# A change to a kernel

A Trainium2 kernel in raw Bass. Each change is traced through the code before it is run; then its result is given, and at the end why.

## The inputs

The reference program's inputs, by name, type and shape:

~~~text
x: float32 [8, 256, 1024]
condB_coeff: float32 [8]
itok_B_2_6: int32 [8]
mask_Bx4096x4096_ik1: int32 [8, 1024, 1024]
L0_cond_W: float32 [1024, 1024]
L0_cond_b: float32 [1024]
L1_cond_W_gate: float32 [2752, 1024]
L1_cond_W_up: float32 [2752, 1024]
L1_cond_W_down: float32 [1024, 2752]
L1_cond_A_gate: float32 [1, 16, 16, 1024]
L1_cond_B_gate: float32 [1, 16, 2752, 16]
L1_cond_A_up: float32 [1, 16, 16, 1024]
L1_cond_B_up: float32 [1, 16, 2752, 16]
L1_cond_A_down: float32 [1, 16, 16, 2752]
L1_cond_B_down: float32 [1, 16, 1024, 16]
~~~

## The kernel

This version passes the check below. Lines that stand in the diff are not repeated here, as marked.

~~~python
from contextlib import ExitStack
import numpy as np
import concourse.bass as bass
from concourse import mybir
P = 128
B, S, H, F, ADAPTERS, RANK = 8, 256, 1024, 2752, 16, 16
LORA_SCALE = 0.5
BLOCKS, PAIR = 4, 2
# ... lines 9 to 14 stand in the diff
S0 = HT * PAIR
GU_AT, DN_AT, _at = [], [], S0
for _n in SEGS:
    GU_AT.append(_at)
    DN_AT.append(_at + 2 * _n)
# ... lines 20 to 25 stand in the diff
    f32, f32r, i32 = mybir.dt.float32, mybir.dt.float32r, mybir.dt.int32
    ACT, ALU = mybir.ActivationFunctionType, mybir.AluOpType
    ds = bass.ds
    def row(t, i):
        if isinstance(i, int):
            return t[:, i, :]
# ... lines 32 to 37 stand in the diff
        def sb(name, shape, dt):
            return ctx.enter_context(nc.sbuf_tensor(name, shape, dt))
        def ps(name):
            return ctx.enter_context(nc.psum_tensor(name, [P, T], f32))
        def sem(name):
            return ctx.enter_context(nc.semaphore(name))
        def sems(name, n):
            return [sem(f"{name}{i}") for i in range(n)]
        raw = sb("raw", [P, RING, H], f32)
        raw_i = raw[:, :, :].bitcast(i32)
        hi = sb("hi", [P, RING, H], f32r)
        lo = sb("lo", [P, RING, H], f32r)
        w_in = sb("w_in", [P, 2, H], f32)
        xh = sb("xh", [P, HT, T], f32r)
        xl = sb("xl", [P, HT, T], f32r)
        x1 = sb("x1", [P, HT, T], f32)
        x1h = sb("x1h", [P, HT, T], f32r)
        x1l = sb("x1l", [P, HT, T], f32r)
        acth = sb("acth", [P, max(SEGS), T], f32r)
        actl = sb("actl", [P, max(SEGS), T], f32r)
        work = sb("work", [P, 2, T], f32)
        stage = sb("stage", [P, 2, T], f32)
        b_in = sb("b_in", [COPIES * R2, 2, max(SEGS) * P], f32)
        bd_in = sb("bd_in", [COPIES * R2, H], f32)
        b_w = sb("b_w", [COPIES * R2, RING, P], f32r)
        a_in = sb("a_in", [P, 2 * PAIR, HT, RANK], f32)
        a_w = sb("a_w", [P, HT, 4 * R2], f32r)
        ad_in = sb("ad_in", [P, PAIR, max(SEGS), RANK], f32)
        ad_w = sb("ad_w", [P, max(SEGS), 2 * R2], f32r)
        t_gate = sb("t_gate", [COPIES * R2, T], f32r)
        t_up = sb("t_up", [COPIES * R2, T], f32r)
        t_down = sb("t_down", [COPIES * R2, T], f32r)
        own_sb = sb("own_sb", [2 * R2, T], f32)
        ident_sb = sb("ident_sb", [P, P], f32)
        bias_sb = sb("bias_sb", [P, HT], f32)
        coeff_sb = sb("coeff_sb", [P, B], f32)
        coeff2 = sb("coeff2", [P, B], f32)
        ncoeff = sb("ncoeff", [P, B], f32)
        silu_warm = sb("silu_warm", [P, 1], f32)
        idx_sb = sb("idx_sb", [1, B], i32)
        gate_ps = [ps("gate_ps0"), ps("gate_ps1")]
        up_ps = [ps("up_ps0"), ps("up_ps1")]
        down_ps = [ps("down_ps0"), ps("down_ps1")]
        ta_ps = ps("ta_ps")
        td_ps = ps("td_ps")
        consts_in = sem("consts_in")
        idx_in = sem("idx_in")
        coeffs_ready = sem("coeffs_ready")
        x_in = sems("x_in", 2)
        xh_ready = sems("xh_ready", 2)
        xl_ready = sems("xl_ready", 2)
        w_loaded = sems("w_loaded", 2)
        w_ident = sems("w_ident", 2)
        raw_loaded = sems("raw_loaded", RING)
        sign_ready = sems("sign_ready", RING)
        wc_ready = sems("wc_ready", RING)
        hi_ready = sems("hi_ready", RING)
        lo_ready = sems("lo_ready", RING)
        chunk_used = sems("chunk_used", RING)
        x1h_ready = sems("x1h_ready", 2)
        x1l_ready = sem("x1l_ready")
        a_loaded = sem("a_loaded")
        ah_ready = sem("ah_ready")
        al_ready = sem("al_ready")
        ad_loaded = sem("ad_loaded")
        adh_ready = sem("adh_ready")
        adl_ready = sem("adl_ready")
        b_loaded = sem("b_loaded")
        bd_loaded = sem("bd_loaded")
        t_done = sem("t_done")
        t_low = sem("t_low")
# ... lines 109 to 114 stand in the diff
        acth_ready = sem("acth_ready")
        act_ready = sem("act_ready")
        down_read = sems("down_read", 2)
        out_stored = sems("out_stored", 2)
        block = ctx.enter_context(nc.Block())
        @block.sync
        def _(sp):
            def met():
                sp.wait_ge(idx_in, 16)
            def load_x(blk, k, acts=0):
                met()
                sp.wait_ge(xl_ready[k % 2], (HT // 2) * blk + k // 2)
                if not isinstance(acts, int):
                    sp.wait_ge(act_ready, acts)
                sp.dma_start(work[:, k % 2, :], x[ds(blk * HT + k, 1), :, :].rearrange("a p n -> p (a n)")
                             ).then_inc(x_in[k % 2], 16)
            def load_chunk(blk, at, it, u, src):
                met()
                sp.wait_ge(lo_ready[u], turn(blk, at, it))
                sp.dma_start(raw[:, u, 0:src.shape[-1]], src).then_inc(raw_loaded[u], 16)
            def load_stage0(blk, it, u):
                if u % 2 == 0:
                    o, par = 2 * it + u // 2, u // 2
                    met()
                    sp.wait_ge(wc_ready[u + 1], (HT // 2) * blk + it)
                    sp.dma_start(w_in[:, par, :], w0[ds(o, 1), :, :].rearrange("a p n -> p (a n)")
                                 ).then_inc(w_loaded[par], 16)
                c = S0 * blk + 4 * it + u
                met()
                sp.wait_ge(lo_ready[u], turn(blk, 0, it))
                sp.dma_start(raw_i[:, u, :], mask[ds(c, 1), :, :].rearrange("a p n -> p (a n)")
                             ).then_inc(raw_loaded[u], 16)
            def load_a_down(seg, adapter):
                for b in range(PAIR):
                    src = a_down[ds(adapter[b], 1), :, SEG_AT[seg] * RANK:(SEG_AT[seg] + SEGS[seg]) * RANK]
                    sp.dma_start(ad_in[:, b, 0:SEGS[seg], :].rearrange("p k r -> p (k r)"),
                                 src.rearrange("a p n -> p (a n)")).then_inc(ad_loaded, 16)
            def load_b_gu(seg, adapter):
                lo_f, n = SEG_AT[seg] * P, SEGS[seg] * P
                for q in range(COPIES):
                    for b in range(PAIR):
                        r = q * R2 + b * RANK
                        sp.dma_start(b_in[r:r + RANK, :, 0:n],
                                     b_gu[ds(adapter[b], 1), :, :, lo_f:lo_f + n].rearrange("a r g n -> (a r) g n")
                                     ).then_inc(b_loaded, 16)
            sp.dma_start(idx_sb[:, :], idx).then_inc(idx_in, 16)
# ... lines 161 to 171 stand in the diff
            sp.wait_ge(idx_in, 16)
            with sp.Fori(0, BLOCKS) as blk:
                adapter = [sp.value_load(idx_sb[0:1, ds(PAIR * blk + b, 1)], min_val=0, max_val=ADAPTERS - 1)
                           for b in range(PAIR)]
                for m, a in enumerate((a_gate, a_up)):
                    for b in range(PAIR):
                        sp.dma_start(a_in[:, PAIR * m + b, :, :].rearrange("p k r -> p (k r)"),
                                     a[ds(adapter[b], 1), :, :].rearrange("a p n -> p (a n)")).then_inc(a_loaded, 16)
                load_a_down(0, adapter)
                load_b_gu(0, adapter)
                with sp.Fori(1, S0 // RING) as it:
                    for u in range(RING):
                        load_stage0(blk, it, u)
                for q in range(COPIES):
                    for b in range(PAIR):
                        r = q * R2 + b * RANK
                        sp.dma_start(bd_in[r:r + RANK, :],
# ... lines 189 to 199 stand in the diff
                            load_chunk(blk, DN_AT[seg], it, u,
                                       wd[ds(4 * it + u, 1), :, cols].rearrange("a p n -> p (a n)"))
                    if seg + 1 < len(SEGS):
                        load_a_down(seg + 1, adapter)
                        load_b_gu(seg + 1, adapter)
                with sp.If(blk < BLOCKS - 1):
                    after = next_block(blk)
                    load_x(after, 0, acts=FT * blk + FT)
                    load_x(after, 1)
                    for u in range(RING):
                        load_stage0(after, 0, u)
                        load_x(after, 2 + u)
                    load_x(after, 6)
                    load_x(after, 7)
        @block.scalar
        def _(act):
            def copy(o, i):
# ... lines 217 to 225 stand in the diff
                act.wait_ge(raw_loaded[u], 16 * (turn(blk, 0, it) + 1))
                nc.scalar.activation(raw[:, u, :], raw_i[:, u, :], ACT.Identity, bias=ncoeff[:, ds(b, 1)],
                                     scale=coeff2[:, ds(b, 1)]).then_inc(sign_ready[u], 1)
            def split_stage0(blk, it, u):
                act.wait_ge(wc_ready[u], (S0 // RING) * blk + it + 1)
                act.wait_ge(chunk_used[u], turn(blk, 0, it))
                copy(hi[:, u, :], raw[:, u, :]).then_inc(hi_ready[u], 1)
            def split_gu(blk, seg, it, u):
                f = 2 * it + u // 2
                met()
# ... lines 236 to 242 stand in the diff
                act.wait_ge(chunk_used[u], turn(blk, DN_AT[seg], it))
                if seg == len(SEGS) - 1:
                    h = 4 * it + u
                    copy(b_w[:, u, :], bd_in[:, ds(h * P, P)])
                act.wait_ge(raw_loaded[u], 16 * (turn(blk, DN_AT[seg], it) + 1))
                copy(hi[:, u, 0:n], raw[:, u, 0:n]).then_inc(hi_ready[u], 1)
            def finish_x1(blk, it, u):
                if u % 2 == 0:
                    return
                o, par = 2 * it + u // 2, u // 2
                met()
                act.wait_ge(chunk_used[u], turn(blk, 0, it) + 1)
                nc.scalar.activation(row(x1, o), gate_ps[par][:, :], ACT.Identity, bias=bias_sb[:, ds(o, 1)])
                nc.scalar.activation(row(x1h, o), gate_ps[par][:, :], ACT.Identity, bias=bias_sb[:, ds(o, 1)]
                                     ).then_inc(x1h_ready[par], 1)
            def form_t(blk, which, src, rows, parts):
                act.wait_ge(t_done, 2 * blk + which + 1)
                for par in range(2):
                    act.wait_ge(out_stored[par], 16 * (HT // 2) * blk)
# ... lines 262 to 277 stand in the diff
            with act.Fori(0, BLOCKS) as blk:
                def stage0_step(it, u):
                    if u == RING - 1:
                        act.wait_ge(raw_loaded[0], 16 * (turn(blk, 0, it + 2) + 1))
                    finish_x1(blk, it, u)
                    form_sign(blk, it + 1 + (u + 1) // RING, (u + 1) % RING)
                    split_stage0(blk, it + 1, u)
                with act.Fori(0, S0 // RING - 2) as it:
                    for u in range(RING):
                        stage0_step(it, u)
                it = S0 // RING - 2
                for u in range(RING - 1):
                    stage0_step(it, u)
                finish_x1(blk, it, RING - 1)
                split_stage0(blk, it + 1, RING - 1)
                act.wait_ge(a_loaded, 16 * 2 * PAIR * (blk + 1))
                copy(a_w[:, :, 0:2 * R2].rearrange("p k (m r) -> p k m r", r=RANK),
                     a_in[:, :, :, :].rearrange("p m k r -> p k m r")).then_inc(ah_ready, 1)
                for u in range(RING):
                    if u == 0:
                        act.wait_ge(b_loaded, 16 * COPIES * PAIR * (len(SEGS) * blk + 1))
                    finish_x1(blk, S0 // RING - 1, u)
                    split_gu(blk, 0, 0, u)
                form_t(blk, 0, ta_ps, 2 * R2, [(t_gate, 0), (t_up, R2)])
                for seg, n in enumerate(SEGS):
                    def finish_act(it, u, then):
# ... lines 304 to 316 stand in the diff
                    copy(ad_w[:, 0:n, 0:R2].rearrange("p k (b r) -> p k b r", r=RANK),
                         ad_in[:, :, 0:n, :].rearrange("p b k r -> p k b r")).then_inc(adh_ready, 1)
                    if seg == len(SEGS) - 1:
                        act.wait_ge(bd_loaded, 16 * COPIES * PAIR * (blk + 1))
                    for u in range(RING):
                        finish_act(2 * n // RING - 1, u, lambda: split_down(blk, seg, 0, u))
                    if seg < len(SEGS) - 1:
                        for u in range(RING):
                            split_down(blk, seg, 1, u)
                        act.wait_ge(b_loaded, 16 * COPIES * PAIR * (len(SEGS) * blk + seg + 2))
                        for u in range(RING):
                            split_gu(blk, seg + 1, 0, u)
                    else:
                        form_t(blk, 1, td_ps, R2, [(t_down, 0)])
                        def store(h):
                            par = h % 2
                            act.wait_ge(down_read[par], (3 * HT // 2) * blk + HT + h // 2 + 1)
                            act.dma_start(out[ds(HT * blk + h, 1), :, :].rearrange("a p n -> p (a n)"),
                                          stage[:, par, :]).then_inc(out_stored[par], 16)
# ... lines 336 to 348 stand in the diff
                                split_stage0(after, 0, u)
                            store(RING + u)
            for par in range(2):
                act.wait_ge(out_stored[par], 16 * (HT // 2) * BLOCKS)
        @block.vector
        def _(dve):
            def sub(o, a, b):
# ... lines 356 to 364 stand in the diff
                if u % 2 == 0:
                    dve.wait_ge(w_loaded[par], 16 * (n + 1))
                    tile = w_in[:, par, ds(o * P, P)]
                    add(tile, tile, ident_sb[:, :]).then_inc(w_ident[par], 1)
                    dve.wait_ge(w_ident[par], n + 1)
                dve.wait_ge(sign_ready[u], n + 1)
                add(raw[:, u, :], raw[:, u, :], w_in[:, par, :]).then_inc(wc_ready[u], 1)
            def split_stage0(blk, it, u):
                dve.wait_ge(hi_ready[u], turn(blk, 0, it) + 1)
                sub(lo[:, u, :], raw[:, u, :], hi[:, u, :]).then_inc(lo_ready[u], 1)
            def split_gu(blk, seg, it, u):
                f = 2 * it + u // 2
# ... lines 377 to 383 stand in the diff
                if seg == len(SEGS) - 1:
                    h = 4 * it + u
                    q = slice(R2, 2 * R2)
                    sub(b_w[q, u, :], bd_in[q, ds(h * P, P)], b_w[q, u, :])
                sub(lo[:, u, 0:n], raw[:, u, 0:n], hi[:, u, 0:n]).then_inc(lo_ready[u], 1)
            def finish_x1(blk, it, u):
                if u % 2 == 0:
                    return
                o, par = 2 * it + u // 2, u // 2
                dve.wait_ge(x1h_ready[par], (HT // 2) * blk + it + 1)
                sub(row(x1l, o), row(x1, o), row(x1h, o)).then_inc(x1l_ready, 1)
            def form_t(blk, which, src, rows, parts):
                n = 2 * blk + which + 1
                dve.wait_ge(t_low, n)
                t = stage[0:rows, 1, :]
# ... lines 399 to 416 stand in the diff
            dve.wait_ge(consts_in, 16 * 4)
            with dve.Fori(0, BLOCKS) as blk:
                def stage0_step(it, u):
                    finish_x1(blk, it, u)
                    form_matrix(blk, it + 1 + (u + 1) // RING, (u + 1) % RING)
                    split_stage0(blk, it + 1, u)
                with dve.Fori(0, S0 // RING - 2) as it:
                    for u in range(RING):
                        stage0_step(it, u)
                it = S0 // RING - 2
                for u in range(RING - 1):
                    stage0_step(it, u)
                finish_x1(blk, it, RING - 1)
                split_stage0(blk, it + 1, RING - 1)
                dve.wait_ge(ah_ready, blk + 1)
                sub(a_w[:, :, 2 * R2:4 * R2].rearrange("p k (m r) -> p k m r", r=RANK),
                    a_in[:, :, :, :].rearrange("p m k r -> p k m r"),
                    a_w[:, :, 0:2 * R2].rearrange("p k (m r) -> p k m r", r=RANK)).then_inc(al_ready, 1)
                for u in range(RING):
                    finish_x1(blk, S0 // RING - 1, u)
                    split_gu(blk, 0, 0, u)
                form_t(blk, 0, ta_ps, 2 * R2, [(t_gate, 0), (t_up, R2)])
                for seg, n in enumerate(SEGS):
                    def finish_act(it, u, then):
                        if u % 2 == 0:
                            return then()
                        f, par = 2 * it + u // 2, u // 2
# ... lines 444 to 455 stand in the diff
                    sub(ad_w[:, 0:n, R2:2 * R2].rearrange("p k (b r) -> p k b r", r=RANK),
                        ad_in[:, :, 0:n, :].rearrange("p b k r -> p k b r"),
                        ad_w[:, 0:n, 0:R2].rearrange("p k (b r) -> p k b r", r=RANK)).then_inc(adl_ready, 1)
                    for u in range(RING):
                        finish_act(2 * n // RING - 1, u, lambda: split_down(blk, seg, 0, u))
                    def finish_down(h):
                        par = h % 2
                        dve.wait_ge(chunk_used[h % RING], turn(blk, DN_AT[seg], h // RING) + 1)
                        if seg:
                            dve.wait_ge(down_read[par], (3 * HT // 2) * blk + (HT // 2) * (seg - 1) + h // 2 + 1)
                        if seg < len(SEGS) - 1:
                            dst = x1[:, h, :]
                        else:
                            dve.wait_ge(out_stored[par], 16 * ((HT // 2) * blk + h // 2))
                            dst = stage[:, par, :]
                        add(dst, x1[:, h, :], down_ps[par][:, :]).then_inc(down_read[par], 1)
                    if seg < len(SEGS) - 1:
                        for u in range(RING):
                            finish_down(u)
                            split_down(blk, seg, 1, u)
                        for u in range(RING):
                            finish_down(RING + u)
                            split_gu(blk, seg + 1, 0, u)
                    else:
                        form_t(blk, 1, td_ps, R2, [(t_down, 0)])
                        more = blk < BLOCKS - 1
# ... lines 482 to 493 stand in the diff
                                split_stage0(blk + 1, 0, u)
        @block.tensor
        def _(pe):
            mm = nc.tensor.matmul
# ... lines 498 to 504 stand in the diff
                if last:
                    end.then_inc(chunk_used[u], 1)
            with pe.Fori(0, BLOCKS) as blk:
                with pe.Fori(0, S0 // RING) as it:
                    for par in range(2):
                        pe.wait_ge(xl_ready[par], (HT // 2) * (blk + 1))
                    for u in range(RING):
                        b, par = u % 2, u // 2
                        if b == 0:
                            pe.wait_ge(x1h_ready[par], (HT // 2) * blk + it)
                        pe.wait_ge(lo_ready[u], turn(blk, 0, it) + 1)
                        cols = slice(b * S, (b + 1) * S)
                        for k in range(HT):
                            three(gate_ps[par][:, cols], u, k, xh[:, k, cols], xl[:, k, cols], k == 0, k == HT - 1)
                pe.wait_ge(al_ready, blk + 1)
                for k in range(HT):
                    if k == 0 or k == HT - 1:
                        pe.wait_ge(x1l_ready, HT * blk + (HT if k else HT - 1))
                    mm(ta_ps[:, :], a_w[:, k, :], x1h[:, k, :], start=k == 0, stop=False)
# ... lines 524 to 547 stand in the diff
                        for u in range(RING):
                            par = u % 2
                            pe.wait_ge(down_read[par], (3 * HT // 2) * blk + (HT // 2) * seg + 2 * it + u // 2)
                            pe.wait_ge(lo_ready[u], turn(blk, DN_AT[seg], it) + 1)
# ... lines 552 to 578 stand in the diff
        "mask": mask.reshape(BLOCKS, PAIR, HT, P, HT, P).transpose(0, 4, 1, 3, 2, 5).reshape(BLOCKS * S0, P, H),
        "coeff": np.broadcast_to(np.asarray(condB_coeff), (P, B)),
# ... lines 581 to 587 stand in the diff
        "idx": np.asarray(itok_B_2_6).reshape(1, B),
        "ident": np.eye(P, dtype=np.float32),
        "own": np.where(rows[:, None] == cols[None, :], np.float32(LORA_SCALE), np.float32(0)),
    }
    arrays = {f"in_{k}": np.ascontiguousarray(v) for k, v in arrays.items()}
    nc = bacc.Bacc("TRN2", target_bir_lowering=False, num_devices=1)
    args = [nc.dram_tensor(k, v.shape, mybir.dt.from_np(v.dtype), kind="ExternalInput").ap() for k, v in arrays.items()]
    args.append(nc.dram_tensor("out", (BLOCKS * HT, P, T), mybir.dt.float32, kind="ExternalOutput").ap())
    build(nc, *args)
    got = run_bass_kernel_spmd(nc, [arrays], core_ids=[0]).results[0]["out"]
    return got.reshape(BLOCKS, H, T).transpose(0, 2, 1).reshape(B, S, H)
~~~

## The check

Each version is built for the chip and then run in the instruction-level simulator with its race detector on. The run must end, and the outputs must be finite and agree with the reference within bounds. A version can fail by a data race, a semaphore race, a deadlock, NaN or inf, wrong values, a read of memory that it has not written, or a refusal by the build. The simulator fills memory that was never written with NaN and refuses most reads of bytes that still belong to an earlier tile. The race detector takes semaphore waits and drains, with what follows from them, as order. Queue order serves between TensorE's matmuls and transposes, except in the row-tile case below; on another engine it does not order a compute instruction's write after an earlier compute instruction's read, whatever the distance. It also counts as data races, when nothing orders them, two engines on one PSUM bank and 32-partition quadrant, reads included; two matmuls from different row tiles of one tiling mode into one bank and quadrant; and two Pool instructions in which different Q7 cores both read or both write the same 16 partitions, the cores being counted from each operand's start partition. A wait on an engine's compute instruction covers its earlier compute instructions. Most reads of SBUF or PSUM bytes last written under another tensor's name are refused, padding included.

## Change 1, to the kernel above

~~~diff
--- before.py
+++ after.py
@@ -9,6 +9,8 @@
 T = PAIR * S
 HT = H // P
 FT = -(-F // P)
+HALF = F % P
+assert 2 * HALF == P
 SEGS = [8, 8, 6]
 SEG_AT = [0, 8, 16]
 RING = 4
@@ -20,6 +22,7 @@
     _at += 2 * _n + HT
 CHUNKS = _at
 TURNS = CHUNKS // RING
+X_SPLIT = [[0, 1], [2], [3], [4], [5], [6], [7], []]
 R2 = PAIR * RANK
 COPIES = 3
 def build(nc, x, mask, coeff, w0, bias, wgu, wd, a_gate, a_up, a_down, b_gu, b_down, idx, ident, own, out):
@@ -32,6 +35,11 @@
         return t[:, ds(i, 1), :].rearrange("p a n -> p (a n)")
     def next_block(blk):
         return nc.s_assert_within(blk + 1, 1, BLOCKS - 1, skip_runtime_bounds_check_because="the branch is taken before the last block only")
+    def is_half(seg, it, u):
+        return seg == len(SEGS) - 1 and isinstance(it, int) and 2 * it + u // 2 == SEGS[seg] - 1
+    def half_of(t, u):
+        c = (u % 2) * HALF
+        return t[:, u - u % 2, :].rearrange("p (k c) -> p k c", c=P)[:, :, c:c + HALF]
     def turn(blk, at, it):
         return TURNS * blk + at // RING + it
     with ExitStack() as ctx:
@@ -109,6 +117,7 @@
         t_sum = sem("t_sum")
         t_own = sem("t_own")
         t_hi = sem("t_hi")
+        t_top = sem("t_top")
         t_ready = sem("t_ready")
         silu_ready = sem("silu_ready")
         gu_read = sems("gu_read", 2)
@@ -161,11 +170,9 @@
             sp.dma_start(coeff_sb[:, :], coeff).then_inc(consts_in, 16)
             sp.dma_start(bias_sb[:, :], bias).then_inc(consts_in, 16)
             sp.dma_start(ident_sb[:, :], ident).then_inc(consts_in, 16)
-            load_x(0, 0)
-            load_x(0, 1)
             load_stage0(0, 0, 0)
-            for k in range(2, HT):
-                load_x(0, k)
+            for k in range(HT):
+                sp.dma_start(x1[:, k, :], x[k, :, :]).then_inc(x_in[k % 2], 16)
             for u in range(1, RING):
                 load_stage0(0, 0, u)
             sp.dma_start(own_sb[:, :], own).then_inc(consts_in, 16)
@@ -189,11 +196,17 @@
                                      b_down[ds(adapter[b], 1), :, :].rearrange("a r n -> (a r) n")
                                      ).then_inc(bd_loaded, 16)
                 for seg, n in enumerate(SEGS):
-                    with sp.Fori(0, 2 * n // RING) as it:
+                    whole = 2 * n // RING - (seg == len(SEGS) - 1)
+                    with sp.Fori(0, whole) as it:
                         for u in range(RING):
                             c = 2 * SEG_AT[seg] + 4 * it + u
                             load_chunk(blk, GU_AT[seg], it, u,
                                        wgu[ds(c, 1), :, :].rearrange("a p n -> p (a n)"))
+                    if seg == len(SEGS) - 1:
+                        for u in range(RING):
+                            c = 2 * SEG_AT[seg] + 4 * whole + u
+                            load_chunk(blk, GU_AT[seg], whole, u,
+                                       wgu[c, :, :] if u < 2 else wgu[c, :, 0:H // 2])
                     with sp.Fori(0, HT // RING) as it:
                         for u in range(RING):
                             cols = slice(SEG_AT[seg] * P, (SEG_AT[seg] + n) * P)
@@ -217,9 +230,9 @@
                 return nc.scalar.activation(o, i, ACT.Copy)
             def met():
                 act.wait_ge(coeffs_ready, 1)
-            def split_x(blk, k):
+            def split_x(blk, k, src=None):
                 act.wait_ge(x_in[k % 2], 16 * ((HT // 2) * blk + k // 2 + 1))
-                copy(xh[:, k, :], work[:, k % 2, :]).then_inc(xh_ready[k % 2], 1)
+                copy(xh[:, k, :], work[:, k % 2, :] if src is None else src).then_inc(xh_ready[k % 2], 1)
             def form_sign(blk, it, u):
                 b = PAIR * blk + u % 2
                 met()
@@ -236,7 +249,11 @@
                 act.wait_ge(chunk_used[u], turn(blk, GU_AT[seg], it))
                 copy(b_w[:, u, :], b_in[:, u % 2, ds(f * P, P)])
                 act.wait_ge(raw_loaded[u], 16 * (turn(blk, GU_AT[seg], it) + 1))
-                copy(hi[:, u, :], raw[:, u, :]).then_inc(hi_ready[u], 1)
+                if is_half(seg, it, u):
+                    copy(half_of(hi, u), raw[:, u, 0:H // 2].rearrange("p (k c) -> p k c", c=HALF)
+                         ).then_inc(hi_ready[u], 1)
+                else:
+                    copy(hi[:, u, :], raw[:, u, :]).then_inc(hi_ready[u], 1)
             def split_down(blk, seg, it, u):
                 n = SEGS[seg] * P
                 met()
@@ -262,16 +279,12 @@
                 copy(stage[0:rows, 0, :], src[rows:2 * rows, :]).then_inc(t_low, 1)
                 act.wait_ge(t_own, 2 * blk + which + 1)
                 for dst, r in parts:
-                    copy(dst[0:R2, :], stage[r:r + R2, 1, :])
-                    last = copy(dst[R2:2 * R2, :], stage[r:r + R2, 1, :])
-                last.then_inc(t_hi, 1)
+                    copy(dst[R2:2 * R2, :], stage[r:r + R2, 1, :]).then_inc(t_hi, 1)
             act.wait_ge(coeffs_ready, 1)
             nc.scalar.activation(silu_warm[:, :], coeff_sb[:, 0:1], ACT.Silu)
-            for k in range(2):
-                split_x(0, k)
             form_sign(0, 0, 0)
-            for k in range(2, HT):
-                split_x(0, k)
+            for k in range(HT):
+                split_x(0, k, x1[:, k, :])
             for u in range(RING):
                 form_sign(0, *divmod(u + 1, RING))
                 split_stage0(0, 0, u)
@@ -304,13 +317,25 @@
                         if u % 2 == 0:
                             return then()
                         f, par = 2 * it + u // 2, u // 2
+                        if is_half(seg, it, u):
+                            act.wait_ge(chunk_used[u - 1], turn(blk, GU_AT[seg], it) + 1)
+                            nc.scalar.activation(work[HALF:P, 0, :], gate_ps[par][0:HALF, :], ACT.Silu
+                                                 ).then_inc(silu_ready, 1)
+                            then()
+                            act.wait_ge(gu_read[par], (FT // 2) * blk + SEG_AT[seg] // 2 + it + 1)
+                            copy(acth[0:HALF, f, :], work[0:HALF, 1, :]).then_inc(acth_ready, 1)
+                            return
                         act.wait_ge(chunk_used[u], turn(blk, GU_AT[seg], it) + 1)
                         nc.scalar.activation(work[:, 0, :], gate_ps[par][:, :], ACT.Silu).then_inc(silu_ready, 1)
                         then()
                         met()
                         act.wait_ge(gu_read[par], (FT // 2) * blk + SEG_AT[seg] // 2 + it + 1)
                         copy(row(acth, f), work[:, 1, :]).then_inc(acth_ready, 1)
-                    with act.Fori(0, 2 * n // RING - 1) as it:
+                    turns = 2 * n // RING - 1 - (seg == len(SEGS) - 1)
+                    with act.Fori(0, turns) as it:
+                        for u in range(RING):
+                            finish_act(it, u, lambda: split_gu(blk, seg, it + 1, u))
+                    for it in range(turns, 2 * n // RING - 1):
                         for u in range(RING):
                             finish_act(it, u, lambda: split_gu(blk, seg, it + 1, u))
                     act.wait_ge(ad_loaded, 16 * PAIR * (len(SEGS) * blk + seg + 1))
@@ -336,13 +361,15 @@
                         more = blk < BLOCKS - 1
                         for u in range(RING):
                             with act.If(more):
-                                split_x(blk + 1, u)
+                                for k in X_SPLIT[u]:
+                                    split_x(blk + 1, k)
                             split_down(blk, seg, 1, u)
                             store(u)
                         for u in range(RING):
                             with act.If(more):
                                 after = next_block(blk)
-                                split_x(after, RING + u)
+                                for k in X_SPLIT[RING + u]:
+                                    split_x(after, k)
                                 if u == 0:
                                     form_sign(after, 0, 0)
                                 form_sign(after, *divmod(u + 1, RING))
@@ -356,9 +383,9 @@
                 return nc.vector.tensor_tensor(o, a, b, ALU.subtract)
             def add(o, a, b):
                 return nc.vector.tensor_tensor(o, a, b, ALU.add)
-            def split_x(blk, k):
+            def split_x(blk, k, src=None):
                 dve.wait_ge(xh_ready[k % 2], (HT // 2) * blk + k // 2 + 1)
-                sub(xl[:, k, :], work[:, k % 2, :], xh[:, k, :]).then_inc(xl_ready[k % 2], 1)
+                sub(xl[:, k, :], work[:, k % 2, :] if src is None else src, xh[:, k, :]).then_inc(xl_ready[k % 2], 1)
             def form_matrix(blk, it, u):
                 o, par = 2 * it + u // 2, u // 2
                 n = (HT // 2) * blk + it
@@ -377,7 +404,11 @@
                 dve.wait_ge(hi_ready[u], turn(blk, GU_AT[seg], it) + 1)
                 q = slice(R2, 2 * R2)
                 sub(b_w[q, u, :], b_in[q, u % 2, ds(f * P, P)], b_w[q, u, :])
-                sub(lo[:, u, :], raw[:, u, :], hi[:, u, :]).then_inc(lo_ready[u], 1)
+                if is_half(seg, it, u):
+                    sub(half_of(lo, u), raw[:, u, 0:H // 2].rearrange("p (k c) -> p k c", c=HALF), half_of(hi, u)
+                        ).then_inc(lo_ready[u], 1)
+                else:
+                    sub(lo[:, u, :], raw[:, u, :], hi[:, u, :]).then_inc(lo_ready[u], 1)
             def split_down(blk, seg, it, u):
                 n = SEGS[seg] * P
                 dve.wait_ge(hi_ready[u], turn(blk, DN_AT[seg], it) + 1)
@@ -399,18 +430,18 @@
                 add(t, src[0:rows, :], stage[0:rows, 0, :]).then_inc(t_sum, 1)
                 dve.wait_ge(t_sum, n)
                 nc.vector.tensor_tensor(t, t, own_sb[0:rows, :], ALU.mult).then_inc(t_own, 1)
-                dve.wait_ge(t_hi, n)
-                for dst, r in parts:
-                    last = sub(dst[2 * R2:3 * R2, :], stage[r:r + R2, 1, :], dst[r:r + R2, :])
-                last.then_inc(t_ready, 1)
+                dve.wait_ge(t_own, n)
+                for i, (dst, r) in enumerate(parts):
+                    m = 3 * blk + 2 * which + i + 1
+                    nc.vector.tensor_copy(dst[0:R2, :], stage[r:r + R2, 1, :]).then_inc(t_top, 1)
+                    dve.wait_ge(t_top, m) if r == 0 else dve.wait_ge(t_hi, m)
+                    sub(dst[2 * R2:3 * R2, :], stage[r:r + R2, 1, :], dst[r:r + R2, :]).then_inc(t_ready, 1)
             dve.wait_ge(consts_in, 16 * 3)
             nc.vector.tensor_scalar(coeff2[:, :], coeff_sb[:, :], 2.0, None, ALU.mult)
             nc.vector.tensor_scalar(ncoeff[:, :], coeff_sb[:, :], -1.0, None, ALU.mult).then_inc(coeffs_ready, 1)
-            for k in range(2):
-                split_x(0, k)
             form_matrix(0, 0, 0)
-            for k in range(2, HT):
-                split_x(0, k)
+            for k in range(HT):
+                split_x(0, k, x1[:, k, :])
             for u in range(RING):
                 form_matrix(0, *divmod(u + 1, RING))
                 split_stage0(0, 0, u)
@@ -444,12 +475,23 @@
                         done = FT * blk + SEG_AT[seg] + f + 1
                         dve.wait_ge(act_ready, done - 1)
                         dve.wait_ge(silu_ready, done)
+                        if is_half(seg, it, u):
+                            nc.vector.tensor_tensor(work[0:HALF, 1, :], work[HALF:P, 0, :], gate_ps[par][HALF:P, :],
+                                                    ALU.mult).then_inc(gu_read[par], 1)
+                            then()
+                            dve.wait_ge(acth_ready, done)
+                            sub(acth[HALF:P, f, :], work[0:HALF, 1, :], acth[0:HALF, f, :]).then_inc(act_ready, 1)
+                            return
                         nc.vector.tensor_tensor(work[:, 1, :], work[:, 0, :], up_ps[par][:, :], ALU.mult
                                                 ).then_inc(gu_read[par], 1)
                         then()
                         dve.wait_ge(acth_ready, done)
                         sub(row(actl, f), work[:, 1, :], row(acth, f)).then_inc(act_ready, 1)
-                    with dve.Fori(0, 2 * n // RING - 1) as it:
+                    turns = 2 * n // RING - 1 - (seg == len(SEGS) - 1)
+                    with dve.Fori(0, turns) as it:
+                        for u in range(RING):
+                            finish_act(it, u, lambda: split_gu(blk, seg, it + 1, u))
+                    for it in range(turns, 2 * n // RING - 1):
                         for u in range(RING):
                             finish_act(it, u, lambda: split_gu(blk, seg, it + 1, u))
                     dve.wait_ge(adh_ready, len(SEGS) * blk + seg + 1)
@@ -482,12 +524,14 @@
                         for u in range(RING):
                             finish_down(u)
                             with dve.If(more):
-                                split_x(blk + 1, u)
+                                for k in X_SPLIT[u]:
+                                    split_x(blk + 1, k)
                             split_down(blk, seg, 1, u)
                         for u in range(RING):
                             finish_down(RING + u)
                             with dve.If(more):
-                                split_x(blk + 1, RING + u)
+                                for k in X_SPLIT[RING + u]:
+                                    split_x(blk + 1, k)
                                 if u == 0:
                                     form_matrix(blk + 1, 0, 0)
                                 form_matrix(blk + 1, *divmod(u + 1, RING))
@@ -498,7 +542,8 @@
             def three(dst, u, k, vh, vl, first, last, lora=None):
                 w = slice(k * P, (k + 1) * P)
                 mm(dst, hi[:, u, w], vh, start=first, stop=False)
-                mm(dst, hi[:, u, w], vl, start=False, stop=False)
+                if vl is not None:
+                    mm(dst, hi[:, u, w], vl, start=False, stop=False)
                 if last and lora is not None:
                     mm(dst, b_w[:, u, :], lora[:, :], start=False, stop=False)
                 end = mm(dst, lo[:, u, w], vh, start=False, stop=last)
@@ -524,24 +569,50 @@
                     end = mm(ta_ps[:, :], a_w[:, k, :], x1l[:, k, :], start=False, stop=k == HT - 1)
                 end.then_inc(t_done, 1)
                 for seg, n in enumerate(SEGS):
-                    with pe.Fori(0, 2 * n // RING) as it:
-                        for u in range(RING):
-                            par = u // 2
-                            if u % 2 == 0:
-                                pe.wait_ge(gu_read[par], (FT // 2) * blk + SEG_AT[seg] // 2 + it)
-                            pe.wait_ge(lo_ready[u], turn(blk, GU_AT[seg], it) + 1)
-                            dst, t = ((gate_ps[par], t_gate), (up_ps[par], t_up))[u % 2]
-                            for k in range(HT):
-                                if k == HT - 1 and seg == 0:
-                                    pe.wait_ge(t_ready, 2 * blk + 1)
-                                three(dst[:, :], u, k, x1h[:, k, :], x1l[:, k, :], k == 0, k == HT - 1, t)
+                    def gate_or_up(it, u):
+                        par = u // 2
+                        if u % 2 == 0:
+                            pe.wait_ge(gu_read[par], (FT // 2) * blk + SEG_AT[seg] // 2 + it)
+                        pe.wait_ge(lo_ready[u], turn(blk, GU_AT[seg], it) + 1)
+                        dst, t = ((gate_ps[par], t_gate), (up_ps[par], t_up))[u % 2]
+                        for k in range(HT):
+                            if k == HT - 1 and seg == 0:
+                                pe.wait_ge(t_hi, 3 * blk + u % 2 + 1)
+                                pe.wait_ge(t_ready, 3 * blk + u % 2 + 1)
+                            three(dst[:, :], u, k, x1h[:, k, :], x1l[:, k, :], k == 0, k == HT - 1, t)
+                    def gate_and_up(it, u):
+                        par, dst = u // 2, gate_ps[u // 2][:, :]
+                        pe.wait_ge(gu_read[par], (FT // 2) * blk + SEG_AT[seg] // 2 + it)
+                        for v in (u, u + 1):
+                            pe.wait_ge(lo_ready[v], turn(blk, GU_AT[seg], it) + 1)
+                        for k in range(HT):
+                            w = slice(k * P, (k + 1) * P)
+                            mm(dst, hi[:, u, w], x1h[:, k, :], start=k == 0, stop=False)
+                            mm(dst, hi[:, u, w], x1l[:, k, :], start=False, stop=False)
+                            if k < HT - 1:
+                                mm(dst, lo[:, u, w], x1h[:, k, :], start=False, stop=False)
+                        mm(dst, b_w[:, u, :], t_gate[:, :], start=False, stop=False)
+                        mm(dst, b_w[:, u + 1, :], t_up[:, :], start=False, stop=False)
+                        for b, v in enumerate((u + 1, u)):
+                            q = slice(b * S, (b + 1) * S)
+                            mm(dst[:, q], lo[:, u, w], x1h[:, HT - 1, q], start=False, stop=b == 1
+                               ).then_inc(chunk_used[v], 1)
+                    with pe.Fori(0, 2 * n // RING - (seg == len(SEGS) - 1)) as it:
+                        for u in range(RING):
+                            gate_or_up(it, u)
+                    if seg == len(SEGS) - 1:
+                        it = 2 * n // RING - 1
+                        gate_or_up(it, 0)
+                        gate_or_up(it, 1)
+                        gate_and_up(it, 2)
                     pe.wait_ge(adl_ready, len(SEGS) * blk + seg + 1)
                     for k in range(n):
                         if k == 0 or k == n - 1:
                             pe.wait_ge(act_ready, FT * blk + SEG_AT[seg] + (n if k else n - 1))
                         start, stop = seg == 0 and k == 0, seg == len(SEGS) - 1 and k == n - 1
-                        mm(td_ps[0:2 * R2, :], ad_w[:, k, :], acth[:, k, :], start=start, stop=False)
-                        end = mm(td_ps[0:2 * R2, :], ad_w[:, k, :], actl[:, k, :], start=False, stop=stop)
+                        end = mm(td_ps[0:2 * R2, :], ad_w[:, k, :], acth[:, k, :], start=start, stop=stop)
+                        if not stop:
+                            end = mm(td_ps[0:2 * R2, :], ad_w[:, k, :], actl[:, k, :], start=False, stop=False)
                     if seg == len(SEGS) - 1:
                         end.then_inc(t_done, 1)
                     with pe.Fori(0, HT // RING) as it:
@@ -552,27 +623,34 @@
                             for k in range(n):
                                 lora = t_down if seg == len(SEGS) - 1 else None
                                 if lora is not None and k == n - 1:
-                                    pe.wait_ge(t_ready, 2 * blk + 2)
-                                three(down_ps[par][:, :], u, k, acth[:, k, :], actl[:, k, :], k == 0, k == n - 1, lora)
+                                    pe.wait_ge(t_hi, 3 * blk + 3)
+                                    pe.wait_ge(t_ready, 3 * blk + 3)
+                                three(down_ps[par][:, :], u, k, acth[:, k, :],
+                                      None if SEG_AT[seg] + k == FT - 1 else actl[:, k, :], k == 0, k == n - 1, lora)
 def kernel(x, condB_coeff, itok_B_2_6, mask_Bx4096x4096_ik1, L0_cond_W, L0_cond_b, L1_cond_W_gate, L1_cond_W_up,
            L1_cond_W_down, L1_cond_A_gate, L1_cond_B_gate, L1_cond_A_up, L1_cond_B_up, L1_cond_A_down,
            L1_cond_B_down):
     import concourse.bacc as bacc
     from concourse.bass_utils import run_bass_kernel_spmd
     FP = FT * P
-    def pad_f(a, axis):
-        widths = [(0, 0)] * a.ndim
-        widths[axis] = (0, FP - F)
-        return np.pad(a, widths)
+    def pad_f(a, axis, before=0):
+        zeros = np.zeros_like(np.take(a, range(HALF), axis))
+        full, half = np.split(a, [F - HALF], axis)
+        return np.concatenate([full, zeros, half] if before else [full, half, zeros], axis)
+    def twice(a, axis):
+        return np.concatenate([a, np.split(a, [F - HALF], axis)[1]], axis)
     def tiles(w, n_out, n_in):
         return w.reshape(n_out, P, n_in, P).transpose(0, 3, 2, 1).reshape(n_out, P, n_in * P)
     x, mask = np.asarray(x), np.asarray(mask_Bx4096x4096_ik1)
     wg, wu = (tiles(pad_f(np.asarray(w), 0), FT, HT) for w in (L1_cond_W_gate, L1_cond_W_up))
+    for w in (wg, wu):
+        w[-1, :, :H // 2] = w[-1].reshape(P, HT, P)[:, :, :HALF].reshape(P, H // 2)
     a_gate, a_up = (np.asarray(a)[0].reshape(ADAPTERS, RANK, HT, P).transpose(0, 3, 2, 1).reshape(ADAPTERS, P, -1)
                     for a in (L1_cond_A_gate, L1_cond_A_up))
-    a_down = pad_f(np.asarray(L1_cond_A_down)[0], 2)
+    a_down = twice(np.asarray(L1_cond_A_down)[0], 2)
     a_down = a_down.reshape(ADAPTERS, RANK, FT, P).transpose(0, 3, 2, 1).reshape(ADAPTERS, P, -1)
-    b_gate, b_up = (pad_f(np.asarray(b)[0].transpose(0, 2, 1), 2) for b in (L1_cond_B_gate, L1_cond_B_up))
+    b_gate, b_up = (pad_f(np.asarray(b)[0].transpose(0, 2, 1), 2, before)
+                    for b, before in ((L1_cond_B_gate, False), (L1_cond_B_up, True)))
     rows, cols = np.arange(2 * R2) % R2 // RANK, np.arange(T) // S
     arrays = {
         "x": x.reshape(BLOCKS, T, HT, P).transpose(0, 2, 3, 1).reshape(BLOCKS * HT, P, T),
@@ -581,7 +659,7 @@
         "w0": tiles(np.asarray(L0_cond_W), HT, HT),
         "bias": np.asarray(L0_cond_b).reshape(HT, P).T,
         "wgu": np.stack([wg, wu], 1).reshape(2 * FT, P, H),
-        "wd": tiles(pad_f(np.asarray(L1_cond_W_down), 1), HT, FT),
+        "wd": tiles(twice(np.asarray(L1_cond_W_down), 1), HT, FT),
         "a_gate": a_gate, "a_up": a_up, "a_down": a_down,
         "b_gu": np.stack([b_gate, b_up], 2),
         "b_down": np.asarray(L1_cond_B_down)[0].transpose(0, 2, 1),
~~~

### Trace

1. Hunks in order.
- Constants: `HALF = 64`, `X_SPLIT`; helpers `is_half`, `half_of`; semaphore `t_top`.
- SP start: block 0 of x goes straight into `x1[:, k, :]`, all on `x_in[k % 2]`, with no `load_x`.
- SP chunks: the last gate/up turn of segment 2 is peeled; slots 2 and 3 load and split half tiles.
- ACT/DVE `split_x` take `src`; `split_gu` and `finish_act` get half branches using `hi`, `lo`, `work`, `acth`.
- `form_t`: ACT writes only rows 32:64; DVE writes rows 0:32; `t_hi`, `t_top`, `t_ready` count three per block.
- The next block's x splits follow `X_SPLIT`.
- PE: `gate_and_up`, `vl` None for the last tile, new `t_hi`/`t_ready` waits.
- Host: `pad_f`, `twice`, packed `wg`/`wu`.

2. Half tile indices. SEGS[2] = 6, so 2*6/4 = 3 turns and `whole` = 2. `is_half` needs 2*it + u//2 == 5, so it = 2, u = 2 or 3. ACT and DVE run `Fori(0, 1)`, then static it = 1, whose `then` is `split_gu(..., 2, u)` with an integer it. The last `finish_act(2, u)` is integer too. Every half is recognised where PE uses `gate_and_up(2, 2)`.

3. Slot use. For u = 3, `half_of(hi, 3)` writes slot 2, columns 64:128 of each 128. Could PE still be reading slot 2 from the previous turn? ACT has waited `chunk_used[2]` for u = 2 and `chunk_used[3]` for u = 3 first. DVE writes `lo` after `hi_ready`, so it inherits those waits. PE waits `lo_ready[2]` and `lo_ready[3]`, covering both halves. The loaded `raw[:, u, 0:512]` is exactly 8*64 columns. Closed.

4. `gate_and_up` sums. For k below 7 it runs hi·xh, hi·xl, lo·xh; at k = 7 the lo product is issued as two 256-column halves, with w still that of k = 7. The first half increments `chunk_used[3]`, the second `chunk_used[2]`. Does ACT read the bank early? `act.wait_ge(chunk_used[u - 1], ...)` is on slot 2, the last matmul. B rows: gate is [half, zeros], up is [zeros, half], so both full-width LoRA matmuls land right.

5. Half activation. ACT writes `work[64:128, 0]` from gate partitions 0:64; DVE waits `silu_ready`, then multiplies it by `gate_ps[par][64:128]` into `work[0:64, 1]`. One input is SBUF and one PSUM, which the Trainium skill's page on PSUM permits (at most one PSUM tensor). ACT waits `gu_read` and writes `acth[0:64, 5]`; DVE waits `acth_ready` and writes `acth[64:128, 5]` from two SBUF inputs that both start at partition 0. `twice` gives 2752 + 64 = 2816 = 22*128 rows, repeating the last 64, so hi and lo meet the same weights. `actl` of that tile is skipped at both uses: `if not stop`, and `None if SEG_AT[seg] + k == FT - 1` (16 + 5 = 21).

6. `form_t`. Per block ACT increments `t_hi` three times, and DVE's m is 3blk+1, +2, +3. For `t_up` r = 32, and DVE waits `t_hi` m before reading ACT's rows; for r = 0 it waits `t_top`. The down case no longer waits `t_hi` on DVE: can `finish_down(1)` overwrite `stage[:, 1, :]` under ACT's copy? It waits `chunk_used[1]`, and PE reached that only after `pe.wait_ge(t_hi, 3 * blk + 3)`. Closed.

7. `X_SPLIT` deadlock question. After k = 0, 1 and `split_down(1, 0)`, SP passes `load_stage0(after, 0, 0)` and loads k = 2, split at u = 1; k = 3 follows u = 1's `lo_ready`, split at u = 2; k = 5 follows u = 3's, split at RING + 0. Each load precedes its consumer. No cycle.

8. Start-up x loads. The removed `load_x` carried `sp.wait_ge(xl_ready[k % 2], ... + k // 2)`, so at most one DMA per `x_in` semaphore was outstanding. Now `sp.dma_start(x1[:, k, :], x[k, :, :]).then_inc(x_in[k % 2], 16)` is issued for k = 0..7 with no wait between. `x_in[0]` has k = 0, 2, 4, 6 in flight. ACT's first wait is `x_in[0] >= 16`, then 32, 48, 64. Can 16 be reached by increments other than those of k = 0? The DMA page of the Trainium skill says each engine posts +1 separately, completion is not FIFO per issuing engine, and two DMAs in flight on one semaphore can satisfy a wait early. So 8 from k = 0 and 8 from k = 2 meet the wait while `x1[:, 0, :]` is partly unlanded. Nothing printed orders k = 2's increments after ACT's wait for 16. That is a wait different increments can meet, with a possible stale read behind it.

9. `consts_in`. DVE waits 48 for coeff, bias, ident, and later 64. `own_sb` is the fourth increment. Formerly its DMA lay behind `load_x(0, 2)`, whose `xl_ready[0] >= 1` comes from DVE after its wait for 48. Now the waits in front of it are `met()` (idx only), `wc_ready >= 0` and `lo_ready >= 0`, all trivial for block 0. So own can supply one of the three sixteens while ident is missing. The same fault a second time.

10. Is `x1` safe later? `finish_x1` overwrites it after `chunk_used`; PE first waits `xl_ready[par] >= 4` for both parities, so all splits have read it. Only the semaphores are at fault.

11. Weighing. The half tile, LoRA and reorder paths close by printed waits. The removed `load_x` waits took with them the order between increments and waits on `x_in`, and between own's increment and the wait for 48 on `consts_in`. Both arise at start-up on every schedule, so a semaphore race should be reported first, ahead of the related data race on `x1`. The remaining doubt is whether the detector treats DMAs of one queue as completing in order.

Verdict before the run: it fails with a semaphore race (chance of passing: 12 in 100).

### Result

The version failed with a semaphore race.

~~~text
SemaphoreRace: SP (I-82) increments semaphore 100:consts_in from 48 to 64 and is not ordered after DVE (I-1823)'s wait for it >= 48, which can be met by SP (I-53) (incremented it to 16), SP (I-54) (incremented it to 32), SP (I-55) (incremented it to 48) and also by SP (I-54) (incremented it to 32), SP (I-55) (incremented it to 48) and this update: on hardware the wait may pass after either.
~~~

## Trying a fix

Step 9 found it: I-82 is the `own_sb` load, and its increment can replace I-53's in DVE's wait for 48. That load must follow the wait, which `coeffs_ready` proves. Step 8's twin on `x_in` needs block 0 to wait for all four loads per parity.

~~~diff
--- before.py
+++ after.py
@@ -176,4 +176,5 @@
             for u in range(1, RING):
                 load_stage0(0, 0, u)
+            sp.wait_ge(coeffs_ready, 1)
             sp.dma_start(own_sb[:, :], own).then_inc(consts_in, 16)
             sp.wait_ge(idx_in, 16)
@@ -232,5 +233,5 @@
                 act.wait_ge(coeffs_ready, 1)
             def split_x(blk, k, src=None):
-                act.wait_ge(x_in[k % 2], 16 * ((HT // 2) * blk + k // 2 + 1))
+                act.wait_ge(x_in[k % 2], 16 * ((HT // 2) * blk + (k // 2 + 1 if src is None else HT // 2)))
                 copy(xh[:, k, :], work[:, k % 2, :] if src is None else src).then_inc(xh_ready[k % 2], 1)
             def form_sign(blk, it, u):
~~~

DVE raises `coeffs_ready` after its wait for 48, so own's increment comes later. In block 0 each `x_in` semaphore reaches 64 only with all four loads, and block 1's loads follow `xl_ready`. Neither wait closes a cycle, since the x loads are issued before SP reaches `coeffs_ready` and DVE needs only the first three constants for it. The remaining risk is a fault in the half-tile or `form_t` paths that this early stop hid. Chance of passing: 80 in 100.

The patched version passed the check.

The run confirms that the two hunks together pass the check; the patched version was not run on a chip. The patch cures the fault by real order. It gives up an overlap: no block 0 split starts before all four loads of its parity. The try's "needs" is too strong, as a semaphore per load would do too. So is its "must follow the wait": own's load could also have a semaphore of its own, or be issued after the three loads that the wait counts have completed. No message named `x_in`, so its hunk is not proven alone.

## Why change 1 failed

The deciding rule stands in the message and on the Trainium skill's DMA page: DMAs that share a semaphore can fill each other's count, so a wait for part of the total needs the later DMA's increment ordered after that wait, or after the increments that the wait counts.

In the passing kernel `load_x(0, k)` stood before own. For k = 2 its wait on `xl_ready[0]` needed DVE's first `split_x`, which follows `dve.wait_ge(consts_in, 16 * 3)`.

On a chip, that page reports stale reads on trn2 from this pattern, so coeff or ident could be read before all of it landed; not run there.

The trace in hindsight. The trace's verdict was right. Step 9 decided it, and its example of ident missing is another case of the same race; the alternative that the message lists leaves out the first increment, which is coeff's.

Step 8's `x_in` finding follows the same rule, but no message reports it; the patched version closes it together with `consts_in`. Step 11 expected a semaphore race first, which fits. Its doubt about completion order on one queue is settled by the alternative that the message lists. Steps 8 and 9 are the deciding steps that hold.

To carry over. When a change removes waits between DMA issues, recheck every semaphore those DMAs or later ones share: for each intermediate wait, ask whether a later DMA's increment can already be in flight, and count other semaphores behind the removed waits too.
